# A change to a kernel

A Trainium2 kernel in raw Bass. Each change is traced through the code before it is run; then its result is given, and at the end why.

## The inputs

From the reference program:

~~~python
kernel_name = 'mk_hybrid_d1_jaxref_r4_5c9068'
~~~

The reference program's inputs, by name, type and shape:

~~~text
L0_attn_a_x: float32 [4, 1024, 256]
L0_attn_a_ln_gamma: float32 [256]
L0_attn_a_ln_beta: float32 [256]
L0_attn_a_w_qkv: float32 [256, 768]
L0_attn_a_b_qkv: float32 [768]
L0_attn_a_w_out: float32 [256, 256]
L0_attn_a_b_out: float32 [256]
L0_attn_b_Wk: float32 [64, 256]
L0_attn_b_Wv: float32 [64, 256]
L0_attn_b_Wq: float32 [64, 256]
L0_attn_b_Wo: float32 [256, 64]
L0_attn_b_ckw: float32 [64, 4]
L0_attn_b_ckb: float32 [64]
L0_attn_b_cvw: float32 [64, 4]
L0_attn_b_cvb: float32 [64]
L0_attn_b_cqw: float32 [64, 4]
L0_attn_b_cqb: float32 [64]
L0_attn_b_mW1: float32 [64, 64]
L0_attn_b_mW2: float32 [64, 64]
L0_attn_b_aW: float32 [64, 256]
L0_attn_b_ab: float32 [64]
L0_attn_b_eW: float32 [64, 256]
L0_attn_b_eb: float32 [64]
L0_attn_b_tW: float32 [64, 256]
L0_attn_b_tb: float32 [64]
L0_attn_b_norm_g: float32 [256]
L0_attn_b_gW: float32 [256, 256]
L0_attn_b_gb: float32 [256]
L0_ffn_weight: float32 [256, 256]
~~~

## The kernel

This version passes the check below. Parts that the changes do not touch are left out, as marked.

~~~python
from collections import namedtuple
from contextlib import ExitStack
import numpy as np
import concourse.bass as bass
from concourse import mybir
ALU = mybir.AluOpType
ACT = mybir.ActivationFunctionType
AX = mybir.AxisListType
F32 = mybir.dt.float32
F32R = mybir.dt.float32r
P = 128
B, T, C = 4, 1024, 256
TOK = B * T
H, HD = 16, 16
CH = C // P
CHUNK = 512
NCH = TOK // CHUNK
TPC = CHUNK // P
NT = TOK // P
# ... lines 20 to 24 left out
    def at(self, base):
        self.base, self.k = base, 0
# ... lines 27 to 34 left out
NCOLS = 20
# ... lines 36 to 39 left out
def moments(dve, steps, src, stats, mv, ready, passed):
    n = src.shape[1]
    for i in range(n):
        steps.did(dve.bn_stats(stats[:, i, :], src[:, i, :]))
    steps.settle()
    dve.sem_inc(passed, 1)
    for i in range(n):
        ins = dve.bn_aggr(mv[:, i, :], stats[:, i, :])
    ins.then_inc(ready, 1)
def normalise(dve, src, mv, rstd, dst, ready):
    n = src.shape[1]
    for i in range(n):
        ins = dve.tensor_scalar(dst[:, i, :], src[:, i, :], mv[:, i, 0:1], rstd[:, i:i + 1], ALU.subtract, ALU.mult)
    ins.then_inc(ready, 1)
SCALARS = (-0.5, LN_EPS, RMS_EPS, 1.0, 0.0)
S_MINUS_HALF, S_LN_EPS, S_RMS_EPS, S_ONE, S_ZERO = range(5)
def scalar(const, which, shape):
    col = const["scalars"][:, which:which + 1]
    for _ in shape[2:]:
        col = col.unsqueeze(len(col.shape))
    return col.to_broadcast(shape)
def inverse_deviation(pool, steps, var, const, tmp, rstd, ready):
    steps.did(pool.tensor_tensor(tmp, var, scalar(const, S_LN_EPS, tmp.shape), ALU.add))
    steps.settle()
    pool.tensor_tensor(rstd, tmp, scalar(const, S_MINUS_HALF, rstd.shape), ALU.pow).then_inc(ready, 1)
# ... lines 65 to 68 left out
KT = T // P
# ... lines 70 to 79 left out
def r32(ap):
    return ap.bitcast(F32R)
# ... lines 82 to 88 left out
    for qk, stack, part in ((0, stacks["q"], Q_PART), (1, stacks["k"], K_PART)):
# ... lines 90 to 93 left out
def project(nc, cols, rows, const, w, qk_parts, stacks, v_all, x_all, heads):
    with ExitStack() as ctx:
        def sb(name, shape, dt=F32):
            return ctx.enter_context(nc.sbuf_tensor("p1_" + name, shape, dt))
# ... lines 98 to 107 left out
        stats, mv = sb("stats", [P, NCH, TPC, 6]), sb("mv", [P, NCH, TPC, 2])
        ln_mul, ln_add = sb("ln_mul", [P, 2]), sb("ln_add", [P, 2])
        tmp, rstd = sb("var_eps", [P, NCH, 2, TPC]), sb("rstd", [P, NCH, 2, TPC])
# ... lines 111 to 124 left out
        own, passed, var_ready, rstd_ready, sums_ready = map(sem, ("vector_steps", "passed", "variance", "rstd", "gain_and_shift"))
        h_ready, hT_turned, hT_ready, x_taken = map(sem, ("h", "hT_in_psum", "hT", "x_plus_y"))
        qk_ready, hi_ready, lo_ready, v_ready, v_taken = map(sem, ("qk_in_psum", "hi", "lo", "v_in_psum", "v_taken"))
        parts_out = [[sem(f"parts_{j}_stored_{k}") for j in range(4)] for k in ("even", "odd")]
        x_c = w["x"].rearrange("(n i p) c -> n p i c", i=TPC, p=P)
# ... lines 130 to 161 left out
        def _(pool):
# ... lines 163 to 174 left out
            def deviation(n):
                pool.wait_ge(var_ready, n + 1)
                v = mv[:, n, :, 1].unsqueeze(1).to_broadcast([P, 2, TPC])
                wide = lambda ap: ap.unsqueeze(2).to_broadcast([P, 2, TPC])
                steps.did(pool.tensor_tensor(tmp[:, n], v, wide(ln_mul[:]), ALU.mult))
                steps.settle()
                steps.did(pool.tensor_tensor(tmp[:, n], tmp[:, n], wide(ln_add[:]), ALU.add))
                steps.settle()
                pool.tensor_tensor(rstd[:, n], tmp[:, n], scalar(const, S_MINUS_HALF, [P, 2, TPC]), ALU.pow).then_inc(rstd_ready, 1)
                pool.wait_ge(rstd_ready, n + 1)
                pool.tensor_tensor(gain[:, n], rstd[:, n, 0], scalar(const, S_ONE, [P, TPC]), ALU.add).then_inc(sums_ready, 1)
                steps.did(pool.tensor_tensor(tmp[:, n, 0], mv[:, n, :, 0], rstd[:, n, 0], ALU.mult))
                steps.settle()
                pool.tensor_tensor(shift[:, n], scalar(const, S_ZERO, [P, TPC]), tmp[:, n, 0], ALU.subtract).then_inc(sums_ready, 1)
# ... lines 189 to 200 left out
            for lo in (0, HALF):
                part = slice(lo, lo + HALF)
# ... lines 203 to 270 left out
                ternary.did(dve.tensor_scalar(const["ternary_scale"][:], small[:, 1:2], 1.0, None, ALU.mult))
# ... lines 272 to 301 left out
        def _(act):
# ... lines 303 to 312 left out
            def plus_y(n):
                act.wait_ge(sums_ready, 2 * n + 2)
                act.wait_ge(h_ready, n + 1)
                for i in range(TPC):
                    at = x_all[:, TPC * n + i]
# ... lines 318 to 407 left out
def load_heads(sp, oT, inverse, heads, n):
    b, half = divmod(n, T // CHUNK)
    at = slice(half * CHUNK, (half + 1) * CHUNK)
# ... lines 411 to 420 left out
def attend(nc, rows, const, x_all, qk_parts, stacks, v_all, oT, inverse, heads):
    with ExitStack() as ctx:
        def sb(name, shape, dt=F32):
            return ctx.enter_context(nc.sbuf_tensor(name, shape, dt))
        def sem(name):
            return ctx.enter_context(nc.semaphore("p2_" + name))
# ... lines 427 to 436 left out
        ps_o = ctx.enter_context(nc.psum_tensor("ps_o", [P, CHUNK], F32))
# ... lines 438 to 449 left out
        EXPS, UNITS = GH * QC * KT, QC * KT
        block = ctx.enter_context(nc.Block())
        @block.sync
        def _(sp):
# ... lines 454 to 461 left out
            def store(g, qc):
                sp.wait_ge(o_taken, QC * g + qc + 1)
                sp.dma_start(oT[bass.ds(g * P, P), qc * CHUNK:(qc + 1) * CHUNK], o_sb[qc][:]).then_inc(o_out[qc], 16)
# ... lines 465 to 498 left out
        def _(pool):
# ... lines 500 to 507 left out
            for n in range(NCH):
                at = x_all[:, TPC * n:TPC * n + TPC]
# ... lines 510 to 522 left out
        def _(act):
# ... lines 524 to 528 left out
            def group(g, u, first=False):
                for qc in range(QC):
                    for kt in range(KT):
                        n = UNITS * g + KT * qc + kt
                        act.wait_ge(pv_done, n)
                        at = UNITS * u + KT * qc + kt
# ... lines 535 to 654 left out
HALF = 64
LO, HI = slice(0, HALF), slice(HALF, P)
MC = 128
NM = T // MC
# ... lines 659 to 662 left out
def mix(ctx, nc, const, cols, oT, inverse, heads, x_all, gate_all, mem, states):
    def sb(name, shape, dt=F32):
        return ctx.enter_context(nc.sbuf_tensor("p3_" + name, shape, dt))
    def sem(name):
        return ctx.enter_context(nc.semaphore("p3_" + name))
    def two(name, shape):
        return [sb(f"{name}{s}", shape) for s in range(2)]
    w_out, w_t, w_p, w_gate = const["w_out"], const["ternary"], const["w_p"], const["w_gate"]
    o = heads["o"]
    hT, zT = two("hT", [P, CH, CHUNK]), two("zT", [P, CH, CHUNK])
    z, hid = sb("z", [P, TPC, C]), sb("hid", [P, TPC, C])
    stats, mv = sb("stats", [P, 2, 2, TPC, 6]), sb("mv", [P, 2, 2, TPC, 2])
    rstd, tmp = sb("rstd", [P, 2, 2, TPC]), sb("tmp", [P, 2, 2, TPC])
# ... lines 676 to 681 left out
    squares = sb("squares", [P, TPC, HALF])
    ab, C_, G, aqb = two("ab", [P, CHUNK]), two("C", [P, CHUNK]), two("G", [P, CHUNK]), two("aqb", [P, CHUNK])
# ... lines 684 to 688 left out
    ps_p = ctx.enter_context(nc.psum_tensor("p3_p", [P, 4, CHUNK], F32))
    w_ready, f_ready, gates_ready = map(sem, ("out_in_psum", "ffn_in_psum", "gates_in_psum"))
    x1_ready, x2_ready, gate_taken = map(sem, ("x1", "x2", "gates_taken"))
    var_z, rstd_z, z_ready, zT_turned, zT_ready = map(sem, ("var_z", "rstd_z", "z", "zT_in_psum", "zT"))
    var_h, rstd_h, h_ready, hT_turned, hT_ready = map(sem, ("var_h", "rstd_h", "hid", "hidT_in_psum", "hidT"))
# ... lines 694 to 702 left out
    own_z, own_h, own_c, own_s, own_p, passed = map(sem, (
# ... lines 704 to 707 left out
    def valid(n):
        return 0 <= n < NCH
    def on_sync(sp):
        def store_early(n):
            s, at = n % 2, slice(CHUNK * n, CHUNK * (n + 1))
# ... lines 713 to 715 left out
        def store_scans(n):
            s, at = n % 2, slice(CHUNK * n, CHUNK * (n + 1))
# ... lines 718 to 720 left out
        def store_late(n):
            s, at, tiles = n % 2, slice(CHUNK * n, CHUNK * (n + 1)), slice(TPC * n, TPC * (n + 1))
# ... lines 723 to 754 left out
    def last_terms(sp):
        tiles, at = slice(TPC * (NCH - 1), TPC * NCH), slice(CHUNK * (NCH - 1), CHUNK * NCH)
# ... lines 757 to 783 left out
    def on_gpsimd(pool):
        steps = Steps(pool, own_p)
        pool.memset(fz[LO], 0.0).then_inc(zeros_set, 1)
        for before, _, _, part in convolutions:
            pool.memset(before[0][part, 0:HALO], 0.0).then_inc(zeros_set, 1)
        def deviation(n, k, var_ready, ready):
            pool.wait_ge(var_ready, n + 1)
            inverse_deviation(pool, steps, mv[:, n % 2, k, :, 1], const, tmp[:, n % 2, k], rstd[:, n % 2, k], ready)
# ... lines 792 to 806 left out
    def on_scalar(act):
# ... lines 808 to 826 left out
        def oldest_taps(n):
            s = n % 2
            act.wait_ge(p_taken, 3 * n + 2)
            if s:
                for before, _, _, part in convolutions:
                    act.activation(before[1][part, 0:HALO], before[0][part, CHUNK:], ACT.Copy).then_inc(halo_set, 1)
# ... lines 833 to 837 left out
            for before, after, col, part in convolutions:
                act.activation(after[s][part], before[s][part, 0:CHUNK], ACT.Identity, bias=cols[part, col + 4:col + 5],
                               scale=cols[part, col:col + 1]).then_inc(pre_ready, 1)
# ... lines 841 to 843 left out
        def means(n):
# ... lines 845 to 848 left out
            act.activation(eta[s][:], ps_p[:, 0], ACT.Copy, scale=0.9, bias=0.05).then_inc(gate_ready, 1)
            act.wait_ge(mean_ready, 2 * n + 2)
            act.activation(keep[s][:], ps_p[:, 1], ACT.Copy, scale=-0.1, bias=1.0).then_inc(gate_ready, 1)
        def theta(n):
# ... lines 853 to 855 left out
            act.activation(small[n % 2][:, :, SMALL_THETA], ps_p[:, 1, 0:TPC], ACT.Copy, scale=0.02).then_inc(th_taken, 1)
        def keys_values(n):
# ... lines 858 to 866 left out
            act.activation(kT[:], kv[:, 0], ACT.Copy).then_inc(kv_taken, 1)
            act.wait_ge(kv_taken, n + 1)
            for i in range(TPC):
                act.activation(squares[:, i], kT[:, i], ACT.Square, scale=0.2,
                               accum_out=small[s][:, i, SMALL_K2:SMALL_K2 + 1]).then_inc(k2_ready, 1)
        def take_gates(n):
            for k in range(2):
                act.wait_ge(gates_ready, 2 * n + k + 1)
                act.activation(gate_all[:, TPC * n + 2 * k:TPC * n + 2 * k + 2], ps_a[:, k], ACT.Copy).then_inc(gate_taken, 1)
        def copy_zT(n):
            act.wait_ge(zT_turned, n + 1)
            if n > 1:
                act.wait_ge(f_ready, 2 * (n - 2) + 2)
            act.activation(zT[n % 2][:], ps_t[:], ACT.Identity, scale=const["ternary_scale"][:]).then_inc(zT_ready, 1)
        def copy_hT(n):
# ... lines 882 to 884 left out
            act.activation(hT[n % 2][:], ps_t[:], ACT.Copy).then_inc(hT_ready, 1)
# ... lines 886 to 903 left out
    def scan_keeps(dve, steps_s, n):
# ... lines 905 to 921 left out
        dve.tensor_copy(small[s][:, :, 3:4], fz[:, :, MC - 1:]).then_inc(scanned, 1)
    def products_of_keys(dve, n):
        s = n % 2
        dve.wait_ge(kq_ready, n + 1)
        dve.tensor_tensor(G[s][:], ps_p[:, 2], C_[s][:], ALU.mult).then_inc(g_ready, 1)
    def on_vector(dve):
        steps_z, steps_h, steps_c, steps_s = Steps(dve, own_z), Steps(dve, own_h), Steps(dve, own_c), Steps(dve, own_s)
        def add_out(n):
            for k in range(2):
                dve.wait_ge(w_ready, 2 * n + k + 1)
                dve.tensor_tensor(x_of(n, 2 * k, 2 * k + 2), x_of(n, 2 * k, 2 * k + 2), ps_a[:, k], ALU.add).then_inc(x1_ready, 1)
            dve.wait_ge(x1_ready, 2 * n + 2)
            moments(dve, steps_z, x_of(n), stats[:, n % 2, 0], mv[:, n % 2, 0], var_z, passed)
        def put_z(n):
            dve.wait_ge(rstd_z, n + 1)
            if n:
                dve.wait_ge(zT_turned, n)
            normalise(dve, x_of(n), mv[:, n % 2, 0], rstd[:, n % 2, 0], z, z_ready)
        def add_ffn(n):
            dve.wait_ge(z_ready, n + 1)
            for k in range(2):
                dve.wait_ge(f_ready, 2 * n + k + 1)
                dve.tensor_tensor(x_of(n, 2 * k, 2 * k + 2), x_of(n, 2 * k, 2 * k + 2), ps_a[:, k], ALU.add).then_inc(x2_ready, 1)
            dve.wait_ge(x2_ready, 2 * n + 2)
            moments(dve, steps_h, x_of(n), stats[:, n % 2, 1], mv[:, n % 2, 1], var_h, passed)
# ... lines 947 to 996 left out
    def on_tensor(pe):
        ident = const["ident"]
# ... lines 999 to 1003 left out
        def turn(src, done):
            for c in range(CH):
                for i in range(TPC):
                    ins = pe.transpose(ps_t[:, c, i * P:(i + 1) * P], src[:, i, c * P:(c + 1) * P], ident[:])
            ins.then_inc(done, 1)
# ... lines 1009 to 1018 left out
        def ffn_products(n):
            pe.wait_ge(zT_ready, n + 1)
# ... lines 1021 to 1033 left out
        def turn_z(n):
# ... lines 1035 to 1037 left out
            elif n:
                pe.wait_ge(zT_ready, n)
            turn(z, zT_turned)
        def turn_h(n):
            pe.wait_ge(h_ready, n + 1)
            if valid(n + 1):
                pe.wait_ge(zT_ready, n + 2)
# ... lines 1045 to 1059 left out
        def gate_means(n):
            pe.wait_ge(p_taken, 3 * n + 3)
            for j, part in enumerate((LO, HI)):
                pe.matmul(ps_p[:, j], const["mean"][part], sig_ea[part], start=True, stop=True).then_inc(mean_ready, 1)
# ... lines 1064 to 1103 left out
def remember(ctx, nc, const, rows, w, mem, x_all, gate_all, out, heads, start, m):
    def sb(name, shape, dt=F32):
        return ctx.enter_context(nc.sbuf_tensor("p4_" + name, shape, dt))
    def sem(name):
        return ctx.enter_context(nc.semaphore("p4_" + name))
    def two(name, shape):
        return [sb(f"{name}{s}", shape) for s in range(2)]
    def flat(tile, rows, width, at=0):
# ... lines 1112 to 1121 left out
    w_o, w_t = const["w_o"], const["ternary"]
    kF, aF, ws1, ws2 = start["kF"], start["aF"], [start["ws1"], flat(m.pre[0][0], B, P)], [start["ws2"], flat(m.pre[1][0], B, P)]
    eF, w2, rF = start["eF"], start["w2"], start["rF"]
    vF = [flat(m.sig_ea, B, MC), flat(m.sig_t, B, MC)]
    vT, kce, small = [m.vT[0], sb("vT1", [P, B, HALF])], [m.kce[0], sb("kce1", [P, B, P])], two("small", [P, B, 6])
    aqb, G, C_, ab = (halves(tile, B, MC) for tile in (m.zT[0], m.zT[1], m.hT[0], m.hT[1]))
    g1, g2 = ([blocks(ap, 2) for ap in halves(tile, B, P)] for tile in heads["o"])
    ace, mixer = (blocks(ap, 2) for ap in halves(heads["inverse"][0], B, P))
    sgF = flat(heads["inverse"][1], B, MC)
    sgT, aT = flat(heads["inverse"][1], B, HALF, B * MC), flat(heads["inverse"][1], B, HALF, B * MC + B * HALF)
    (ds, u), (eT, dz) = halves(m.G[0], B, HALF), halves(m.aqb[0], B, HALF)
    sq, sq_act = flat(m.kv_c[0], B, HALF), m.q_c[0].rearrange("p (j b n) -> p j b n", j=2, b=B)
# ... lines 1134 to 1140 stand in the diff
    NEAR = slice(0, B * HALF)
    def cols(b, n):
        return slice(b * n, (b + 1) * n)
    def split(ap):
        return ap.rearrange("p (b n) -> p b n", b=B)
    w_in, set0 = start["weights_loaded"], m.states_zeroed
    chain_in, out_in = ([sem(f"{k}{s}") for s in range(2)] for k in ("chain_terms", "output_terms"))
    z_ready, sg_ready, aF_ready, aT_ready = map(sem, ("z1_in_psum", "sigmoids_and_w2", "aF", "aT"))
    p_ready, e_ready, da_ready, slope_ready, lhs_ready = map(sem, ("predictions_in_psum", "eF_and_eT", "da_in_psum", "slope", "mixer_and_ace"))
    squares_a, squares_e, norm_ready, pow_ready, g_ready, st_ready, ws_ready = map(sem, (
        "a_norms", "e_norms", "gradient_norms", "inverse_norms", "gradients", "states_in_psum", "states"))
    z2_ready, sg2_ready, h_ready, ah_ready, G2_ready, hab_ready, r_ready, rF_ready = map(sem, (
        "z2_in_psum", "sigmoid_2", "h", "ah_in_psum", "G2", "h_scaled", "r_in_psum", "rF"))
    o_ready, ms_ready, rms_ready, gated, y_ready = map(sem, ("out_in_psum", "mean_squares", "inverse_rms", "gated", "y"))
    var_ready, rstd_ready, zn_ready, zT_turned, zT_ready, f_ready, x4_ready, x4_out = map(sem, (
        "variance", "rstd", "z", "zT_in_psum", "zT", "ffn_in_psum", "x4", "x4_stored"))
    zTlo_ready = sem("zT_lo")
    da_taken, passed, gate_ready = sem("da_taken"), sem("passed"), sem("gate_biased")
    NORM_STEPS, WEIGHTS = B + 2, 16 * 2
    own_n, own_s, own_p, own_v, own_a = map(sem, ("norm_steps", "stats_steps", "mean_square_steps", "variance_steps", "slope_steps"))
    out_c = out.rearrange("(b c p) n -> c p b n", b=B, p=P)
# ... lines 1162 to 1168 stand in the diff
            return m.rearrange("p (b c) n -> c p b n", b=B)[c]
        return m.rearrange("p (b c n) -> c p b n", b=B, c=NM)[c]
    def on_sync(sp):
        def load_chain(c):
            s = c % 2
            if c > 1:
                sp.wait_ge(ws_ready, 2 * (c - 1))
            kv = terms("kv", c)
            for dst, src in ((kF[s][LO], kv[LO]), (vF[s][HI], kv[HI]), (vT[s][:], terms("vT", c)), (kce[s][:], terms("kce", c)), (small[s][:], terms("small", c))):
                sp.dma_start(dst, src).then_inc(chain_in[s], 16)
        def load_out(c):
            s = c % 2
            if c > 1:
                sp.wait_ge(r_ready, c - 1)
            for dst, name in ((aqb, "aqb"), (G, "G"), (C_, "C"), (ab, "ab")):
                sp.dma_start(dst[s][:], terms(name, c)).then_inc(out_in[s], 16)
        def store(c):
            sp.wait_ge(x4_ready, 2 * c + 2)
            sp.dma_start(out_c[c], x_c[c]).then_inc(x4_out, 16)
# ... lines 1188 to 1190 left out
        sp.wait_ge(m.f_ready, 2 * NCH)
        sp.wait_ge(m.gates_ready, 2 * NCH)
        load_out(0)
        for c in STEPS:
            if c == NM // 2 - 1:
                m.stored(sp, 1)
            if valid(c + 1):
                load_chain(c + 1)
                load_out(c + 1)
            if c == 0:
# ... lines 1201 to 1207 stand in the diff
            for b in range(B):
                ins = fn(b)
            ins.then_inc(done, 1)
        def c1(c):
            s = c % 2
            pe.wait_ge(chain_in[s], 16 * 5 * (c // 2 + 1))
            if c:
                pe.wait_ge(ws_ready, 2 * c - 1)
                pe.wait_ge(da_taken, c)
            each(lambda b: pe.matmul(bank[0][LO, cols(b, MC)], ws1[s][:, b, 0:HALF], kF[s][:, b], start=True, stop=True), z_ready)
            each(lambda b: pe.matmul(bank[1][:, cols(b, HALF)], kF[s][:, b], ws1[s][:, b, 0:HALF], start=True, stop=True), z_ready)
            if c:
                pe.wait_ge(ws_ready, 2 * c)
            each(lambda b: pe.transpose(bank[2][:, cols(b, HALF)], ws2[s][LO, b], ident[LO, 0:HALF]), z_ready)
        def c2(c):
            s = c % 2
            pe.wait_ge(aF_ready, c + 1)
            each(lambda b: pe.matmul(bank[0][HI, cols(b, MC)], ws2[s][:, b, 0:HALF], aF[s][:, b], start=True, stop=True), p_ready)
            pe.wait_ge(sg_ready, 3 * c + 3)
            each(lambda b: pe.matmul(bank[2][:, cols(b, HALF)], aF[s][:, b], ws2[s][:, b, 0:HALF], start=True, stop=True), p_ready)
        def c3(c):
            pe.wait_ge(aT_ready, c + 1)
            pe.wait_ge(e_ready, 2 * c + 1)
            each(lambda b: pe.matmul(bank[1][:, cols(b, HALF)], eF[:, b], w2[:, b], start=True, stop=True), da_ready)
        def c4(c):
            s = c % 2
            pe.wait_ge(lhs_ready, c + 1)
            for j, (lhs, grad, state) in enumerate(((kce[s], g1[s], ws1[s]), (ace, g2[s], ws2[s]))):
                pe.wait_ge(g_ready, 2 * c + j + 1)
                for b in range(B):
                    o_b = bank[2 * j][:, cols(b, P)]
                    lhs_b = lhs[:, b] if j == 0 else lhs[:, b].rearrange("p a n -> p (a n)")
# ... lines 1240 to 1289 stand in the diff
        pe.wait_ge(set0, 10)
        pe.wait_ge(m.gate_ready, 2 * NCH)
        pe.wait_ge(m.th_taken, NCH)
        pe.wait_ge(m.hT_ready, NCH)
        pe.wait_ge(m.gate_taken, 2 * NCH)
        c1(0)
# ... lines 1296 to 1320 stand in the diff
            act.activation(sgF[LO], split(bank[0][LO]), ACT.Sigmoid).then_inc(sg_ready, 1)
            act.wait_ge(z_ready, 3 * c + 2)
            act.activation(sgT[:], split(bank[1][:, NEAR]), ACT.Sigmoid).then_inc(sg_ready, 1)
            act.wait_ge(z_ready, 3 * c + 3)
            act.activation(w2[HI], split(bank[2][HI, NEAR]), ACT.Copy).then_inc(sg_ready, 1)
        def squares(src, j, ready, count, done):
            act.wait_ge(ready, count)
            for b in range(B):
                act.activation(sq_act[:, j, b], src[:, b], ACT.Square, accum_out=norms[:, j, b:b + 1]).then_inc(done, 1)
        def c4(c):
# ... lines 1331 to 1368 stand in the diff
            return ap.to_broadcast([P, B, HALF])
        def slope(c):
            pool.wait_ge(sg_ready, 3 * c + 2)
            pool.tensor_tensor(u[:], sgT[:], scalar(const, S_ONE, u.shape), ALU.subtract).then_inc(own_a, 1)
            pool.wait_ge(own_a, 2 * c + 1)
            pool.wait_ge(aT_ready, c + 1)
            pool.tensor_tensor(u[:], u[:], aT[:], ALU.mult).then_inc(own_a, 1)
            pool.wait_ge(own_a, 2 * c + 2)
            if c:
                pool.wait_ge(da_taken, c)
            pool.tensor_tensor(ds[:], sgT[:], u[:], ALU.subtract).then_inc(slope_ready, 1)
        def left_sides(c):
# ... lines 1381 to 1383 left out
                pool.wait_ge(ws_ready, 2 * c)
            ident2 = const["ident2"][:].unsqueeze(1).to_broadcast([P, B, HALF])
            for j in range(2):
                pool.tensor_tensor(mixer[:, :, j], ident2, wide(small[s][:, :, 2 + j:3 + j]), ALU.mult)
            for j in range(2):
                ins = pool.tensor_tensor(ace[:, :, j], aT[:], wide(small[s][:, :, j:j + 1]), ALU.mult)
# ... lines 1390 to 1400 stand in the diff
            pool.tensor_tensor(gate_c[c], gate_c[c], rows[:, ROW_GB:ROW_GB + 1].to_broadcast([P, B, C]), ALU.add).then_inc(gate_ready, 1)
        def inverse_norms(c):
            pool.wait_ge(norm_ready, c + 1)
# ... lines 1404 to 1436 stand in the diff
            dve.wait_ge(sg_ready, 3 * c + 1)
            dve.tensor_tensor(aF[c % 2][LO], split(bank[0][LO]), sgF[LO], ALU.mult).then_inc(aF_ready, 1)
            dve.wait_ge(sg_ready, 3 * c + 2)
            if c:
                dve.wait_ge(lhs_ready, c)
                dve.wait_ge(squares_a, B * c)
            dve.tensor_tensor(aT[:], split(bank[1][:, NEAR]), sgT[:], ALU.mult).then_inc(aT_ready, 1)
        def c2(c):
            dve.wait_ge(p_ready, 2 * c + 1)
            dve.tensor_tensor(eF[HI], split(bank[0][HI]), vF[c % 2][HI], ALU.subtract).then_inc(e_ready, 1)
            dve.wait_ge(p_ready, 2 * c + 2)
# ... lines 1448 to 1456 stand in the diff
            norm_steps.at(NORM_STEPS * c)
            dve.wait_ge(squares_a, B * (c + 1))
            dve.wait_ge(squares_e, B * (c + 1))
            norm_steps.did(dve.scalar_tensor_tensor(out=norms[:, 2], in0=norms[:, 0], scalar=0.04, in1=norms[:, 1], op0=ALU.mult, op1=ALU.mult))
            dve.wait_ge(da_ready, c + 1)
            dve.wait_ge(slope_ready, c + 1)
            dve.tensor_tensor(dz[:], split(bank[1][:, NEAR]), ds[:], ALU.mult).then_inc(da_taken, 1)
            dve.wait_ge(da_taken, c + 1)
            norm_steps.settle()
            for b in range(B):
                norm_steps.did(dve.tensor_tensor_reduce(sq[:, b], dz[:, b], dz[:, b], small[s][:, b, SMALL_K2:SMALL_K2 + 1], norms[:, 2, b:b + 1],
                                                        ALU.mult, ALU.add, norms[:, 3, b:b + 1]))
            norm_steps.settle()
            dve.tensor_scalar(norms[:, 4], norms[:, 3], RMS_EPS ** 2, None, ALU.max).then_inc(norm_ready, 1)
            if valid(c - 3):
                lower_zT(c - 3)
            dve.wait_ge(pow_ready, c + 1)
            norm_steps.did(dve.scalar_tensor_tensor(out=factor[:], in0=norms[:, 5], scalar=1.0, in1=small[s][:, :, SMALL_THETA], op0=ALU.min, op1=ALU.mult))
            norm_steps.settle()
# ... lines 1476 to 1540 stand in the diff
        def sb(name, shape):
            return ctx.enter_context(nc.sbuf_tensor("p4_" + name, shape, F32))
        start = {k: [sb(f"{k}{i}", [P, B, MC]) for i in range(2)] for k in ("kF", "aF")}
        start.update(ws1=sb("ws1", [P, B, P]), ws2=sb("ws2", [P, B, P]), eF=sb("eF", [P, B, MC]), w2=sb("w2", [P, B, HALF]), rF=sb("rF", [P, B, MC]))
        start["weights_loaded"] = ctx.enter_context(nc.semaphore("p4_weights_loaded"))
        states = (start["ws1"][HI], start["ws2"][HI], start["kF"][0][HI], start["kF"][1][HI], start["aF"][0][HI], start["aF"][1][HI],
                  start["eF"][LO], start["w2"][LO], start["rF"][HI], const["w_o"][HI])
        first = mix(ctx, nc, const, cols, oT, inverse, heads, x_all, gate_all, mem, states)
# ... lines 1549 to 1551 left out
        def _(sp):
            for tile, name in ((start["ws1"], "m1T"), (start["ws2"], "m2T")):
                sp.dma_start(tile[LO].rearrange("p b (j n) -> p (b j) n", j=2),
                             w[name].unsqueeze(1).to_broadcast([HALF, 2 * B, HALF])).then_inc(start["weights_loaded"], 16)
# ... lines 1556 to 1573 left out
def build(nc, t, out):
    with ExitStack() as ctx:
        def sb(name, shape, dt=F32):
            return ctx.enter_context(nc.sbuf_tensor(name, shape, dt))
        def dram(name, shape, dt=F32):
            return nc.dram_tensor(name, shape, dt).ap()
        cols, rows, x_all = sb("cols", [P, NCOLS]), sb("rows", [P, 4, C]), sb("x_all", [P, NT, C])
        const = {"ident": sb("ident", [P, P]), "minus_ident": sb("minus_ident", [P, P]), "ident2": sb("ident2", [P, HALF]),
                 "zeros": sb("zeros", [P, MC]), "mean": sb("mean", [P, P]), "scalars": sb("scalars", [P, len(SCALARS)]),
                 "ab_init": sb("ab_init", [P, 1]), "signed_mean": sb("signed_mean", [P, 1]), "ternary": sb("ternary", [P, CH, C]), "ternary_scale": sb("ternary_scale", [P, 1]),
                 "w_out": sb("w_out", [P, CH, C]), "w_p": sb("w_p", [P, CH, 3 * P]), "w_gate": sb("w_gate", [P, CH, C]), "w_o": sb("w_o", [P, C])}
        qk_parts = dram("qk_parts", (2, B * C, PARTS, T))
        oT, inverse = dram("oT", (NG * P, T)), dram("inverse_sums", (B * H, T))
        heads = {"o": [sb(f"heads{i}", [P, CH, CHUNK]) for i in range(2)], "inverse": [sb(f"inverse{i}", [P, CH, CHUNK]) for i in range(2)],
                 "loaded": [ctx.enter_context(nc.semaphore(f"heads{i}_loaded")) for i in range(2)],
                 "divided": ctx.enter_context(nc.semaphore("heads_divided"))}
# ... lines 1590 to 1600 left out
def lay_out(inp):
# ... lines 1602 to 1606 left out
    cols = np.zeros((P, NCOLS), np.float32)
    for v, at in ((attn("ln_gamma"), COL_GAMMA), (attn("ln_beta"), COL_BETA), (attn("b_qkv")[:2 * C], COL_BQK)):
        cols[:, at:at + v.size // P] = v.reshape(-1, P).T
    for part, at, n in ((LO, COL_KV, "ck"), (HI, COL_KV, "cv"), (LO, COL_Q, "cq")):
        cols[part, at:at + 4] = memo(n + "w")
        cols[part, at + 4] = memo(n + "b")
    for part, at, n in ((LO, COL_GATE_B, "eb"), (HI, COL_GATE_B, "ab"), (HI, COL_THETA_B, "tb")):
        cols[part, at] = memo(n)
# ... lines 1615 to 1632 left out
~~~

## The check

Each version is built for the chip and then run in the instruction-level simulator with its race detector on. The run must end, and the outputs must be finite and agree with the reference within bounds. A version can fail by a data race, a semaphore race, a deadlock, NaN or inf, wrong values, a read of memory that it has not written, or a refusal by the build. The simulator fills memory that was never written with NaN and refuses most reads of bytes that still belong to an earlier tile.

## Change 1, to the kernel above

~~~diff
--- before.py
+++ after.py
@@ -1134,7 +1134,8 @@
     sg2, h, hab, G2 = (flat(tile, B, MC) for tile in (m.eta[0], m.keep[0], m.ab[0], m.C_[0]))
     z, junk = m.z, m.hid
     zT, zT_lo = sb("zT", [P, CH, B * P]), sb("zT_lo", [P, CH, B * P])
-    norms, factor, ms = sb("norms", [P, 6, B]), sb("factor", [P, B]), sb("ms", [P, 3, B])
+    norms, factor = sb("norms", [P, 6, B]), sb("factor", [P, B])
+    ms, ms_last = sb("ms", [P, 3, B]), sb("ms_last", [P, 3, B])
     stats, mv, rstd, tmp = sb("stats", [P, B, 6]), sb("mv", [P, B, 2]), sb("rstd", [P, B]), sb("tmp", [P, B])
     bank = [m.ps_p[:, 0], m.ps_p[:, 1], m.ps_t[:, 0], m.ps_t[:, 1]]
     ps_o, ps_g = m.ps_a, m.ps_p[:, 2:4]
@@ -1162,7 +1163,25 @@
     x_c, gate_c = ([a[:].rearrange("p (b c) n -> p c b n", b=B)[:, c] for c in range(NM)] for a in (x_all, gate_all))
     def valid(c):
         return 0 <= c < NM
-    STEPS = range(NM + 3)
+    LAST = NM - 1
+    HB = B // 2
+    STEPS = range(NM)
+    def part(tile, k):
+        return tile if k is None else tile[:, HB * k:HB * (k + 1)]
+    def batches(k):
+        return range(B) if k is None else range(HB * k, HB * (k + 1))
+    def upto(c, k):
+        return c + 1 + (k or 0)
+    def hidden_ps(k):
+        return split(bank[3][:]) if k is None else bank[3 - k][:, 0:HB * MC].rearrange("p (b n) -> p b n", b=HB)
+    def out_ps(c):
+        return m.ps_p[:, 0:2].rearrange("p k (a n) -> p k a n", a=2) if c == LAST - 1 else ps_o
+    def ffn_ps(c):
+        return m.ps_p[:, 0:2] if c == LAST - 1 else ps_g
+    def ms_of(c):
+        return ms_last if c == LAST else ms
+    def turned_ps(c, k):
+        return ffn_ps(c) if k is None else ps_g[:, k].rearrange("p (g n) -> p g n", g=CH)
     def terms(name, c):
         m = mem[name]
         if len(m.shape) == 3:
@@ -1201,7 +1220,12 @@
                 m.last_terms(sp)
             if valid(c - 3):
                 store(c - 3)
-        sp.wait_ge(x4_out, 16 * NM)
+        store(LAST - 2)
+        store(LAST - 1)
+        for k in range(2):
+            sp.wait_ge(x4_ready, 2 * LAST + k + 1)
+            sp.dma_start(part(out_c[LAST], k), part(x_c[LAST], k)).then_inc(x4_out, 16)
+        sp.wait_ge(x4_out, 16 * (NM + 1))
     def on_tensor(pe):
         ident = const["ident"]
         def each(fn, done):
@@ -1240,50 +1264,58 @@
                     pe.matmul(o_b, lhs_b, grad[:, b].rearrange("p a n -> p (a n)"), start=True, stop=False)
                     ins = pe.matmul(o_b, mixer[:, b].rearrange("p a n -> p (a n)"), state[:, b], start=False, stop=True)
                 ins.then_inc(st_ready, 1)
-        def o1(c):
+        def o1(c, k=None):
             s = c % 2
             pe.wait_ge(out_in[s], 16 * 4 * (c // 2 + 1))
             pe.wait_ge(rF_ready, c)
             pe.wait_ge(g_ready, 2 * c + 2)
-            for b in range(B):
-                o_b = bank[3][:, cols(b, MC)]
-                pe.matmul(o_b, g1[s][:, b].rearrange("p a n -> p (a n)"), G[s][:, b], start=True, stop=False)
-                ins = pe.matmul(o_b, ws1[s][:, b], aqb[s][:, b], start=False, stop=True)
+            for i, b in enumerate(batches(k)):
+                pe.matmul(hidden_ps(k)[:, i], g1[s][:, b].rearrange("p a n -> p (a n)"), G[s][:, b], start=True, stop=False)
+                ins = pe.matmul(hidden_ps(k)[:, i], ws1[s][:, b], aqb[s][:, b], start=False, stop=True)
             ins.then_inc(z2_ready, 1)
-        def o2(c):
-            pe.wait_ge(h_ready, c + 1)
-            each(lambda b: pe.matmul(bank[3][:, cols(b, MC)], aF[c % 2][:, b], h[:, b], start=True, stop=True), ah_ready)
-        def o3(c):
+        def o2(c, k=None):
+            pe.wait_ge(h_ready, upto(c, k))
+            for i, b in enumerate(batches(k)):
+                ins = pe.matmul(hidden_ps(k)[:, i], aF[c % 2][:, b], h[:, b], start=True, stop=True)
+            ins.then_inc(ah_ready, 1)
+        def o3(c, k=None):
             s = c % 2
-            pe.wait_ge(G2_ready, c + 1)
-            pe.wait_ge(hab_ready, c + 1)
-            for b in range(B):
-                o_b = bank[3][LO, cols(b, MC)]
-                pe.matmul(o_b, g2[s][:, b, 0], G2[:, b], start=True, stop=False)
-                ins = pe.matmul(o_b, ws2[s][:, b, 0:HALF], hab[:, b], start=False, stop=True)
+            pe.wait_ge(G2_ready, upto(c, k))
+            pe.wait_ge(hab_ready, upto(c, k))
+            for i, b in enumerate(batches(k)):
+                pe.matmul(hidden_ps(k)[LO, i], g2[s][:, b, 0], G2[:, b], start=True, stop=False)
+                ins = pe.matmul(hidden_ps(k)[LO, i], ws2[s][:, b, 0:HALF], hab[:, b], start=False, stop=True)
             ins.then_inc(r_ready, 1)
-        def o4(c):
-            pe.wait_ge(rF_ready, c + 1)
-            pe.wait_ge(gated, c)
-            each(lambda b: pe.matmul(ps_o[:, b // 2, b % 2], rF[:, b], w_o[:], start=True, stop=True), o_ready)
-        def turn(c):
-            pe.wait_ge(zn_ready, c + 1)
+        def o4(c, k=None):
+            pe.wait_ge(rF_ready, upto(c, k))
+            if c == LAST:
+                pe.wait_ge(gated, LAST - 1)
+            elif c < LAST - 1:
+                pe.wait_ge(gated, c)
+            for b in batches(k):
+                ins = pe.matmul(out_ps(c)[:, b // 2, b % 2], rF[:, b], w_o[:], start=True, stop=True)
+            ins.then_inc(o_ready, 1)
+        def turn(c, k=None):
+            pe.wait_ge(zn_ready, upto(c, k))
             if c == 0:
                 pe.wait_ge(m.g_ready, NCH)
                 pe.wait_ge(m.kv_taken, NCH)
-            pe.wait_ge(x4_ready, 2 * c)
+            if c == LAST - 1:
+                pe.wait_ge(gated, c + 1)
+            else:
+                pe.wait_ge(x4_ready, 2 * (c if c < LAST else LAST - 1))
             for g in range(CH):
-                for b in range(B):
-                    ins = pe.transpose(ps_g[:, g, cols(b, P)], z[:, b, g * P:(g + 1) * P], ident[:])
+                for i, b in enumerate(batches(k)):
+                    ins = pe.transpose(turned_ps(c, k)[:, g, cols(i, P)], z[:, b, g * P:(g + 1) * P], ident[:])
             ins.then_inc(zT_turned, 1)
-        def ffn(c):
-            pe.wait_ge(zT_ready, c + 1)
-            pe.wait_ge(zTlo_ready, c + 1)
-            for b in range(B):
-                for k, part in enumerate((zT, zT_lo)):
+        def ffn(c, k=None):
+            pe.wait_ge(zT_ready, upto(c, k))
+            pe.wait_ge(zTlo_ready, upto(c, k))
+            for b in batches(k):
+                for j, rows_j in enumerate((zT, zT_lo)):
                     for g in range(CH):
-                        ins = pe.matmul(ps_g[:, b // 2, cols(b % 2, C)], r32(part[:, g, cols(b, P)]), r32(w_t[:, g]),
-                                        start=k == 0 and g == 0, stop=k == 1 and g == CH - 1)
+                        ins = pe.matmul(ffn_ps(c)[:, b // 2, cols(b % 2, C)], r32(rows_j[:, g, cols(b, P)]), r32(w_t[:, g]),
+                                        start=j == 0 and g == 0, stop=j == 1 and g == CH - 1)
                 if b % 2:
                     ins.then_inc(f_ready, 1)
         pe.wait_ge(w_in, WEIGHTS)
@@ -1296,25 +1328,38 @@
         for c in STEPS:
             if valid(c - 1):
                 o1(c - 1)
-            if valid(c):
-                c2(c)
+            c2(c)
             if valid(c - 1):
                 o2(c - 1)
-            if valid(c):
-                c3(c)
+            c3(c)
             if valid(c - 3):
                 turn(c - 3)
             if valid(c - 1):
                 o3(c - 1)
-            if valid(c - 1) and not valid(c):
-                o4(c - 1)
             if valid(c - 3):
                 ffn(c - 3)
             if valid(c + 1):
                 c4(c)
                 c1(c + 1)
-            if valid(c - 1) and valid(c):
-                o4(c - 1)
+                if valid(c - 1):
+                    o4(c - 1)
+        o1(LAST, 0)
+        o1(LAST, 1)
+        o4(LAST - 1)
+        o2(LAST, 0)
+        o2(LAST, 1)
+        o3(LAST, 0)
+        o3(LAST, 1)
+        o4(LAST, 0)
+        o4(LAST, 1)
+        turn(LAST - 2)
+        ffn(LAST - 2)
+        turn(LAST - 1)
+        turn(LAST, 0)
+        ffn(LAST - 1)
+        turn(LAST, 1)
+        ffn(LAST, 0)
+        ffn(LAST, 1)
     def on_scalar(act):
         def c1(c):
             act.wait_ge(z_ready, 3 * c + 1)
@@ -1331,38 +1376,50 @@
             for j, state in enumerate((ws1, ws2)):
                 act.wait_ge(st_ready, 2 * c + j + 1)
                 act.activation(state[1 - c % 2][:], split(bank[2 * j][:]), ACT.Copy).then_inc(ws_ready, 1)
-        def sigmoid2(c):
-            act.wait_ge(z2_ready, c + 1)
-            act.activation(sg2[:], split(bank[3][:]), ACT.Sigmoid).then_inc(sg2_ready, 1)
-        def r_out(c):
-            act.wait_ge(r_ready, c + 1)
-            act.activation(rF[LO], split(bank[3][LO]), ACT.Copy).then_inc(rF_ready, 1)
-        def mean_squares(c):
-            act.wait_ge(o_ready, c + 1)
+        def sigmoid2(c, k=None):
+            act.wait_ge(z2_ready, upto(c, k))
+            act.activation(part(sg2, k), hidden_ps(k), ACT.Sigmoid).then_inc(sg2_ready, 1)
+        def r_out(c, k=None):
+            act.wait_ge(r_ready, upto(c, k))
+            act.activation(part(rF[LO], k), hidden_ps(k)[LO], ACT.Copy).then_inc(rF_ready, 1)
+        def mean_squares(c, k=None):
+            act.wait_ge(o_ready, upto(c, k))
             if c:
-                act.wait_ge(ms_ready, B * c)
-            for b in range(B):
-                act.activation(junk[:, b], ps_o[:, b // 2, b % 2], ACT.Square, scale=C ** -0.5,
-                               accum_out=ms[:, 0, b:b + 1]).then_inc(ms_ready, 1)
-        def copy_zT(c):
-            act.wait_ge(zT_turned, c + 1)
-            act.activation(r32(zT[:]), ps_g[:], ACT.Identity, scale=const["ternary_scale"][:]).then_inc(zT_ready, 1)
+                act.wait_ge(ms_ready, B * c + HB * (k or 0))
+            for b in batches(k):
+                act.activation(junk[:, b], out_ps(c)[:, b // 2, b % 2], ACT.Square, scale=C ** -0.5,
+                               accum_out=ms_of(c)[:, 0, b:b + 1]).then_inc(ms_ready, 1)
+        def copy_zT(c, k=None):
+            act.wait_ge(zT_turned, upto(c, k))
+            if c > LAST - 2:
+                act.wait_ge(f_ready, 2 * c)
+            at = slice(0, B * P) if k is None else cols(k, HB * P)
+            act.activation(r32(zT[:, :, at]), turned_ps(c, k), ACT.Identity, scale=const["ternary_scale"][:]).then_inc(zT_ready, 1)
         for c in STEPS:
-            if valid(c):
-                c1(c)
-                squares(aT, 0, aT_ready, c + 1, squares_a)
+            c1(c)
+            squares(aT, 0, aT_ready, c + 1, squares_a)
             if valid(c - 2):
                 mean_squares(c - 2)
             if valid(c - 1):
                 sigmoid2(c - 1)
-            if valid(c):
-                squares(eT, 1, e_ready, 2 * c + 2, squares_e)
+            squares(eT, 1, e_ready, 2 * c + 2, squares_e)
             if valid(c - 3):
                 copy_zT(c - 3)
             if valid(c - 1):
                 r_out(c - 1)
             if valid(c + 1):
                 c4(c)
+        sigmoid2(LAST, 0)
+        sigmoid2(LAST, 1)
+        mean_squares(LAST - 1)
+        r_out(LAST, 0)
+        r_out(LAST, 1)
+        mean_squares(LAST, 0)
+        mean_squares(LAST, 1)
+        copy_zT(LAST - 2)
+        copy_zT(LAST - 1)
+        copy_zT(LAST, 0)
+        copy_zT(LAST, 1)
         act.wait_ge(ws_ready, 2 * (NM - 1))
     def on_gpsimd(pool):
         def wide(ap):
@@ -1390,11 +1447,11 @@
             ins.then_inc(lhs_ready, 1)
         def power(src, dst, done):
             pool.tensor_tensor(dst, src, scalar(const, S_MINUS_HALF, [P, B]), ALU.pow).then_inc(done, 1)
-        def scale_h(c):
-            pool.wait_ge(h_ready, c + 1)
+        def scale_h(c, k=None):
+            pool.wait_ge(h_ready, upto(c, k))
             if c:
                 pool.wait_ge(r_ready, c)
-            pool.tensor_tensor(hab[:], h[:], ab[c % 2][:], ALU.mult).then_inc(hab_ready, 1)
+            pool.tensor_tensor(part(hab, k), part(h, k), part(ab[c % 2], k), ALU.mult).then_inc(hab_ready, 1)
         def bias_gate(c):
             if valid(c + 1):
                 pool.wait_ge(g_ready, 2 * (c + 1) + 2)
@@ -1404,33 +1461,43 @@
             power(norms[:, 4], norms[:, 5], pow_ready)
         def inverse_rms(c):
             pool.wait_ge(ms_ready, B * (c + 1))
-            if c:
+            ms_c = ms_of(c)
+            if 0 < c < LAST:
                 pool.wait_ge(gated, c)
-            pool.tensor_tensor(ms[:, 1], ms[:, 0], scalar(const, S_RMS_EPS, [P, B]), ALU.add).then_inc(own_p, 1)
+            pool.tensor_tensor(ms_c[:, 1], ms_c[:, 0], scalar(const, S_RMS_EPS, [P, B]), ALU.add).then_inc(own_p, 1)
             pool.wait_ge(own_p, c + 1)
-            power(ms[:, 1], ms[:, 2], rms_ready)
-        def deviation(c):
-            pool.wait_ge(var_ready, c + 1)
-            variance_steps.at(c)
-            inverse_deviation(pool, variance_steps, mv[:, :, 1], const, tmp[:], rstd[:], rstd_ready)
+            power(ms_c[:, 1], ms_c[:, 2], rms_ready)
+        def deviation(c, k=None):
+            pool.wait_ge(var_ready, upto(c, k))
+            if c > LAST - 2:
+                pool.wait_ge(zn_ready, c)
+            variance_steps.at(upto(c, k) - 1)
+            inverse_deviation(pool, variance_steps, part(mv[:, :, 1], k), const, part(tmp[:], k), part(rstd[:], k), rstd_ready)
         variance_steps = Steps(pool, own_v)
         for c in STEPS:
             if valid(c - 3):
                 deviation(c - 3)
-            if valid(c):
-                slope(c)
-            if valid(c + 1) and valid(c):
+            slope(c)
+            if valid(c + 1):
                 left_sides(c)
             if valid(c - 2):
                 inverse_rms(c - 2)
             if valid(c - 1):
                 scale_h(c - 1)
-            if valid(c):
-                inverse_norms(c)
+            inverse_norms(c)
             if c == 0:
                 m.memory_terms(pool, NCH - 1)
             if valid(c - 1):
                 bias_gate(c - 1)
+        scale_h(LAST, 0)
+        scale_h(LAST, 1)
+        bias_gate(LAST)
+        inverse_rms(LAST - 1)
+        deviation(LAST - 2)
+        inverse_rms(LAST)
+        deviation(LAST - 1)
+        deviation(LAST, 0)
+        deviation(LAST, 1)
     def on_vector(dve, scan_steps):
         norm_steps, stat_steps = Steps(dve, own_n), Steps(dve, own_s)
         def c1(c):
@@ -1448,9 +1515,10 @@
             if c:
                 dve.wait_ge(squares_e, B * c)
             dve.tensor_tensor(eT[:], split(bank[2][:, NEAR]), vT[c % 2][:], ALU.subtract).then_inc(e_ready, 1)
-        def lower_zT(c):
-            dve.wait_ge(zT_ready, c + 1)
-            dve.scalar_tensor_tensor(out=r32(zT_lo[:]), in0=ps_g[:], scalar=const["ternary_scale"][:], in1=zT[:],
+        def lower_zT(c, k=None):
+            dve.wait_ge(zT_ready, upto(c, k))
+            at = slice(0, B * P) if k is None else cols(k, HB * P)
+            dve.scalar_tensor_tensor(out=r32(zT_lo[:, :, at]), in0=turned_ps(c, k), scalar=const["ternary_scale"][:], in1=zT[:, :, at],
                                      op0=ALU.mult, op1=ALU.subtract).then_inc(zTlo_ready, 1)
         def c3(c):
             s = c % 2
@@ -1476,65 +1544,87 @@
             for src, dst in ((dz, g1), (eT, g2)):
                 dve.tensor_tensor(dst[s][:], src[:].unsqueeze(2).to_broadcast([P, B, 2, HALF]),
                                   factor[:].unsqueeze(2).unsqueeze(3).to_broadcast([P, B, 2, HALF]), ALU.mult).then_inc(g_ready, 1)
-        def o1(c):
-            dve.wait_ge(sg2_ready, c + 1)
+        def o1(c, k=None):
+            dve.wait_ge(sg2_ready, upto(c, k))
             if c:
                 dve.wait_ge(hab_ready, c)
-            dve.tensor_tensor(h[:], split(bank[3][:]), sg2[:], ALU.mult).then_inc(h_ready, 1)
-        def o2(c):
-            dve.wait_ge(ah_ready, c + 1)
-            dve.tensor_tensor(G2[:], split(bank[3][:]), C_[c % 2][:], ALU.mult).then_inc(G2_ready, 1)
-        def add_output(c):
+            dve.tensor_tensor(part(h, k), hidden_ps(k), part(sg2, k), ALU.mult).then_inc(h_ready, 1)
+        def o2(c, k=None):
+            dve.wait_ge(ah_ready, upto(c, k))
+            dve.tensor_tensor(part(G2, k), hidden_ps(k), part(C_[c % 2], k), ALU.mult).then_inc(G2_ready, 1)
+        def scale_output(c, k=None):
             dve.wait_ge(rms_ready, c + 1)
             dve.wait_ge(gate_ready, c + 1)
-            stat_steps.at(2 * B * c)
-            for b in range(B):
-                ins = dve.scalar_tensor_tensor(out=gate_c[c][:, b], in0=ps_o[:, b // 2, b % 2], scalar=ms[:, 2, b:b + 1], in1=gate_c[c][:, b],
+            for b in batches(k):
+                ins = dve.scalar_tensor_tensor(out=gate_c[c][:, b], in0=out_ps(c)[:, b // 2, b % 2], scalar=ms_of(c)[:, 2, b:b + 1], in1=gate_c[c][:, b],
                                                op0=ALU.mult, op1=ALU.mult)
             ins.then_inc(gated, 1)
-            dve.wait_ge(gated, c + 1)
-            dve.tensor_tensor(x_c[c], x_c[c], gate_c[c], ALU.add).then_inc(y_ready, 1)
-        def statistics(c):
-            stat_steps.at(B * c)
-            dve.wait_ge(y_ready, c + 1)
+        def add_output(c, k=None):
+            dve.wait_ge(gated, upto(c, k))
+            dve.tensor_tensor(part(x_c[c], k), part(x_c[c], k), part(gate_c[c], k), ALU.add).then_inc(y_ready, 1)
+        def statistics(c, k=None):
+            stat_steps.at(B * c + HB * (k or 0))
+            dve.wait_ge(y_ready, upto(c, k))
             if c:
                 dve.wait_ge(zn_ready, c)
-            moments(dve, stat_steps, x_c[c], stats, mv, var_ready, passed)
-        def put_z(c):
-            dve.wait_ge(rstd_ready, c + 1)
+            moments(dve, stat_steps, part(x_c[c], k), part(stats, k), part(mv, k), var_ready, passed)
+        def put_z(c, k=None):
+            dve.wait_ge(rstd_ready, upto(c, k))
             if c:
                 dve.wait_ge(zT_turned, c)
-            normalise(dve, x_c[c], mv, rstd, z, zn_ready)
-        def add_ffn(c):
-            for k in range(2):
-                dve.wait_ge(f_ready, 2 * c + k + 1)
-                x_k = x_c[c][:, 2 * k:2 * k + 2]
-                dve.tensor_tensor(x_k, x_k, ps_g[:, k].rearrange("p (a n) -> p a n", a=2), ALU.add).then_inc(x4_ready, 1)
+            normalise(dve, part(x_c[c], k), part(mv, k), part(rstd, k), part(z, k), zn_ready)
+        def add_ffn(c, k=None):
+            for i in range(2) if k is None else (k,):
+                dve.wait_ge(f_ready, 2 * c + i + 1)
+                x_k = x_c[c][:, 2 * i:2 * i + 2]
+                dve.tensor_tensor(x_k, x_k, ffn_ps(c)[:, i].rearrange("p (a n) -> p a n", a=2), ALU.add).then_inc(x4_ready, 1)
         for c in STEPS:
-            if valid(c):
-                c1(c)
+            c1(c)
             if valid(c - 3):
                 put_z(c - 3)
             if valid(c - 1):
                 o1(c - 1)
-            if valid(c):
-                c2(c)
+            c2(c)
             if valid(c - 1):
                 o2(c - 1)
-            if valid(c):
-                c3(c)
-                if c == 0:
-                    m.scan_keeps(dve, scan_steps, NCH - 1)
-                    m.products_of_keys(dve, NCH - 1)
-                if valid(c - 3):
-                    add_ffn(c - 3)
-            elif valid(c - 3):
-                lower_zT(c - 3)
+            c3(c)
+            if c == 0:
+                m.scan_keeps(dve, scan_steps, NCH - 1)
+                m.products_of_keys(dve, NCH - 1)
+            if valid(c - 3):
+                add_ffn(c - 3)
             if valid(c - 2):
-                add_output(c - 2)
-                statistics(c - 2)
-            if not valid(c) and valid(c - 3):
-                add_ffn(c - 3)
+                scale_output(c - 2)
+                if valid(c + 1):
+                    add_output(c - 2)
+                    statistics(c - 2)
+        o1(LAST, 0)
+        o1(LAST, 1)
+        o2(LAST, 0)
+        o2(LAST, 1)
+        add_output(LAST - 2)
+        statistics(LAST - 2)
+        scale_output(LAST - 1)
+        put_z(LAST - 2)
+        scale_output(LAST, 0)
+        add_output(LAST - 1)
+        lower_zT(LAST - 2)
+        statistics(LAST - 1)
+        scale_output(LAST, 1)
+        add_output(LAST, 0)
+        add_output(LAST, 1)
+        put_z(LAST - 1)
+        statistics(LAST, 0)
+        statistics(LAST, 1)
+        add_ffn(LAST - 2)
+        put_z(LAST, 0)
+        lower_zT(LAST - 1)
+        put_z(LAST, 1)
+        lower_zT(LAST, 0)
+        lower_zT(LAST, 1)
+        add_ffn(LAST - 1)
+        add_ffn(LAST, 0)
+        add_ffn(LAST, 1)
     return Remember(on_sync, on_gpsimd, on_scalar, on_vector, on_tensor)
 def mix_and_remember(nc, const, cols, rows, w, oT, inverse, heads, x_all, gate_all, mem, out):
     with ExitStack() as ctx:
~~~

### Trace

1. Hunks in order, with B=4, NM=8, LAST=7, HB=2.
 - `ms_last` [P,3,4] is added (48 bytes a partition).
 - `STEPS` shrinks to range(8). Helpers `part`, `batches`, `upto`, `hidden_ps`, `out_ps`, `ffn_ps`, `ms_of`, `turned_ps` appear.
 - SP: stores 5 and 6, then two half stores. The final wait becomes 16·9.
 - PE: `o1`..`o4`, `turn` and `ffn` take a half index k. A tail is written out, and `o4(6)` leaves the loop.
 - ACT, Pool, DVE: the same halving and explicit tails. `add_output` is split into `scale_output` and `add_output`.
 - PSUM moves: chunk 7 hidden halves use bank[3] and bank[2]; chunk 6 output and FFN use `m.ps_p[:, 0:2]` (bank[0], bank[1]); chunk 7 transposes use one bank of `ps_g` per half.

2. Chunks 0 to 5 in the loop. With k None, `upto(c)` is c+1, `hidden_ps` is all of bank[3], `out_ps` is `ps_o` and `ffn_ps` is `ps_g`. First trip c=0: `c2`, `c3`, `c4`, `c1(1)`. Trip c=4: `o1(3)`, `turn(1)`, `ffn(1)`, `o4(3)` with `gated` 3, unchanged. Trip c=7: `o1(6)`, `c2(7)`, `o2(6)`, `c3(7)`, `turn(4)`, `o3(6)`, `ffn(4)`. DVE ends that trip with `scale_output(5)`, which makes `gated` 6; `add_output(5)` is deferred.

3. Is bank[2] free when `o1(7,1)` writes it? Its last users are the transpose and product of chunk 7, read by ACT into `w2` and by DVE into `eT`. `c2(7)` waits `sg_ready` 24. `pe.wait_ge(g_ready, 2 * c + 2)` is 16, and g2 is made from `eT` after DVE has waited for `squares_e`, which needs `e_ready` 16. Both readers are done. Bank[3] is covered by `rF_ready` 7, after `r_out(6)`.

4. The halves of chunk 7. `z2_ready`, `sg2_ready`, `h_ready`, `ah_ready`, `hab_ready`, `G2_ready`, `r_ready` and `rF_ready` each reach 7 after chunk 6, then 8 and 9. The waits are `upto(7,0)`=8 and `upto(7,1)`=9. Each half rewrites its bank only after the DVE read of the former contents: `o2` waits `h_ready`, `o3` waits `G2_ready` and `hab_ready`. ACT's sigmoid read precedes because DVE waited `sg2_ready`. `hab` is protected by `r_ready` 7, `h` by `hab_ready` 7 and by `ah_ready` 7, already waited for.

5. `o4(6)` drops its `gated` wait. Are bank[0] and bank[1] free? It follows `o1(7,*)` on PE, which held for `g_ready` 16. That implies `dz` has read bank[1]; `aF_ready` 8 and `e_ready` 15 cover bank[0], and `sgF`, `sgT` were awaited by DVE. They are free.

6. The dropped wait also guarded `ms[:, 0]`: `mean_squares(6)` overwrites it while Pool's `inverse_rms(5)` may still read it. Pool waits `own_p` 6 after that read, then issues `inverse_norms(7)`, whose `pow_ready` 8 precedes `g_ready` 16 and hence `o4(6)` and `o_ready` 7. The read is complete. `ms[:, 2]` is rewritten only after `gated` 6, by the `0 < c < LAST` branch.

7. Does rF survive until `o4(6)` has read it? `r_out(7,0)` waits `r_ready` 8, given by `o3(7,0)`, queued behind `o4(6)` on PE. The Trainium skill states that matmuls start and complete in program order, so the read is finished.

8. `o4(7,0)` and `o4(7,1)` write one bank each of `ps_a`, after `pe.wait_ge(gated, LAST - 1)` = 6, that is after `scale_output(5)`. `o_ready` goes 7, 8, 9. `mean_squares(7,0)` reads bank 0 of `ps_a` while PE may write bank 1, so no bank is shared. Its waits on `ms_ready` are 28 and 30. `inverse_rms(7)` waits 32, so all four columns of `ms_last[:, 0]` exist; rows 1 and 2 are written before they are read. It needs no `gated` wait, as `ms_last` has no former reader.

9. Step counters. `statistics` uses bases 20, 24, 28, 30 and counts 4, 4, 2, 2, so `own_s` ends at 32. `variance_steps.at(upto - 1)` gives 5, 6, 7, 8, one step each. The removed `stat_steps.at(2 * B * c)` made no step. `own_p` reaches 8 with wait c+1. `gated` goes 7, 8, 9, and the last three `add_output` calls wait 7, 8, 9; all increments come from DVE's FIFO queue.

10. Could the tails deadlock?
 - DVE: `statistics(5)` gives `var_ready` 6. `scale_output(6)` needs `rms_ready` 7: Pool `inverse_rms(6)`, ACT `mean_squares(6)`, PE `o4(6)`, all reachable.
 - `put_z(5)` needs `deviation(5)`, next on Pool. `scale_output(7,0)` needs `inverse_rms(7)`, hence `r_out(7,1)`, which rests on DVE's earlier `o2(7,1)`.
 - `lower_zT(5)` needs `copy_zT(5)` and `turn(5)`: `zn_ready` 6 and `x4_ready` 10, both given.
 - `statistics(6)` feeds `deviation(6)`, then `put_z(6)` (`zT_turned` 6), then `turn(6)` (`zn_ready` 7, `gated` 7).
 - `add_ffn(5)` needs `ffn(5)`, ahead of `turn(6)` on PE. `put_z(7,0)` needs `zT_turned` 7, from `turn(6)`. `turn(7,0)` needs `zn_ready` 8 and `x4_ready` 12.
 - `ffn(6)` needs `lower_zT(6)`, which follows `put_z(7,0)`. `turn(7,1)` needs `put_z(7,1)`, whose `zT_turned` wait is 7. No cycle remains.

11. `zT` and `zT_lo` are single buffers. `copy_zT(6)` waits `f_ready` 12 and both halves of chunk 7 wait 14, so `ffn(6)` has read both tensors before either is overwritten; `lower_zT` follows through `zT_ready`. `copy_zT(5)` relies on `zT_turned` 6, behind `ffn(4)` on PE. `ffn(7,0)` writes `ps_g[:, 0]` after `zT_ready` 8 and `zTlo_ready` 8; DVE's half 1 reads the other bank.

12. `turn(6)` into bank[0]/bank[1] omits `x4_ready`, but `gated` 7 follows both readers of the output there. `add_ffn(6)` reads the same banks after `f_ready` 13 and 14, and nobody writes them again. `turn(7,0)` into `ps_g` waits `x4_ready` 12, after `add_ffn(5)`.

13. `rstd`, `mv` and z: `deviation(7,k)` waits `zn_ready` 7, after `put_z(6)`; the halves are disjoint. `statistics(7,k)` also waits `zn_ready` 7. `put_z(7,1)` writes z[:, 2:4], already turned by `turn(6)`.

14. Shapes: `turned_ps(7,k)` is [P,2,256], matching `zT[:, :, at]`; FFN columns `cols(b, P)` match that order. Matmul groups in one bank run one after another, so a `start` clears only finished groups. DVE has one PSUM input each time, and Pool has none. The stores give 7+2 DMAs, equal to 16·9; `x4_ready` ends at 16.

15. Weighing: no fault was found in hazards, counts or order. The riskiest access is chunk 6's output in bank[0]/bank[1] without a `gated` wait, closed by `pe.wait_ge(g_ready, 2 * c + 2)` in `o1(7)`. The total SBUF space cannot be formed, but growth is 48 bytes. The forecast is a pass.

Verdict before the run: it passes the check (chance of passing: 88 in 100).

### Result

The version passed the check. It also gave the right result on a Trainium2 chip.

## Why change 1 passed

A near version failed with a data race:

~~~text
RaceCondition: Single-core race (core 0)
WRITE(p4_ms) without proper synchronization with prior op READ(p4_ms) which is Pool instruction #288, but this WRITE is only synchronized with Pool instructions through #286.
Prior Instruction I-12246 :  PL TensorTensor wait:S[p4_gated]>=6 out=[dt.float32@p4_ms_set+4:[[12, 128], [1, 4]]] in=[dt.float32@p4_ms_set:[[12, 128], [1, 4]], dt.float32@scalars_set+2:[[5, 128], [0, 4]]] op=AluOpType.add  update:S[p4_mean_square_steps]++1
[cut]
~~~

From that version to this one:

~~~diff
--- before.py
+++ after.py
@@ -1135,5 +1135,6 @@
     z, junk = m.z, m.hid
     zT, zT_lo = sb("zT", [P, CH, B * P]), sb("zT_lo", [P, CH, B * P])
-    norms, factor, ms = sb("norms", [P, 6, B]), sb("factor", [P, B]), sb("ms", [P, 3, B])
+    norms, factor = sb("norms", [P, 6, B]), sb("factor", [P, B])
+    ms, ms_last = sb("ms", [P, 3, B]), sb("ms_last", [P, 3, B])
     stats, mv, rstd, tmp = sb("stats", [P, B, 6]), sb("mv", [P, B, 2]), sb("rstd", [P, B]), sb("tmp", [P, B])
     bank = [m.ps_p[:, 0], m.ps_p[:, 1], m.ps_t[:, 0], m.ps_t[:, 1]]
@@ -1178,4 +1179,6 @@
     def ffn_ps(c):
         return m.ps_p[:, 0:2] if c == LAST - 1 else ps_g
+    def ms_of(c):
+        return ms_last if c == LAST else ms
     def turned_ps(c, k):
         return ffn_ps(c) if k is None else ps_g[:, k].rearrange("p (g n) -> p g n", g=CH)
@@ -1386,5 +1389,5 @@
             for b in batches(k):
                 act.activation(junk[:, b], out_ps(c)[:, b // 2, b % 2], ACT.Square, scale=C ** -0.5,
-                               accum_out=ms[:, 0, b:b + 1]).then_inc(ms_ready, 1)
+                               accum_out=ms_of(c)[:, 0, b:b + 1]).then_inc(ms_ready, 1)
         def copy_zT(c, k=None):
             act.wait_ge(zT_turned, upto(c, k))
@@ -1459,9 +1462,10 @@
         def inverse_rms(c):
             pool.wait_ge(ms_ready, B * (c + 1))
-            if c:
+            ms_c = ms_of(c)
+            if 0 < c < LAST:
                 pool.wait_ge(gated, c)
-            pool.tensor_tensor(ms[:, 1], ms[:, 0], scalar(const, S_RMS_EPS, [P, B]), ALU.add).then_inc(own_p, 1)
+            pool.tensor_tensor(ms_c[:, 1], ms_c[:, 0], scalar(const, S_RMS_EPS, [P, B]), ALU.add).then_inc(own_p, 1)
             pool.wait_ge(own_p, c + 1)
-            power(ms[:, 1], ms[:, 2], rms_ready)
+            power(ms_c[:, 1], ms_c[:, 2], rms_ready)
         def deviation(c, k=None):
             pool.wait_ge(var_ready, upto(c, k))
@@ -1553,5 +1557,5 @@
             dve.wait_ge(gate_ready, c + 1)
             for b in batches(k):
-                ins = dve.scalar_tensor_tensor(out=gate_c[c][:, b], in0=out_ps(c)[:, b // 2, b % 2], scalar=ms[:, 2, b:b + 1], in1=gate_c[c][:, b],
+                ins = dve.scalar_tensor_tensor(out=gate_c[c][:, b], in0=out_ps(c)[:, b // 2, b % 2], scalar=ms_of(c)[:, 2, b:b + 1], in1=gate_c[c][:, b],
                                                op0=ALU.mult, op1=ALU.mult)
             ins.then_inc(gated, 1)
~~~

The riskiest place is the mean-square buffer of chunk 7. Besides `rF_ready`, PE's `o4(7,0)` waits only for `pe.wait_ge(gated, LAST - 1)`, value 6, which follows `inverse_rms(5)` but not `inverse_rms(6)`. The kernel before the change waited `pe.wait_ge(gated, c)`, value 7, before chunk 7's output. `gated` 7 follows `rms_ready` 7, so Pool had finished with chunk 6.

The line that keeps this right is `return ms_last if c == LAST else ms`. ACT's `mean_squares(7,0)` then writes a buffer that Pool is not still reading.

The near version had only `ms`. Its message names the reader, a Pool add from `p4_ms` that waits `S[p4_gated]>=6`. That is `inverse_rms(6)`. The printed part of the message does not name the writer, but the `accum_out=ms[:, 0, b:b + 1]` of `mean_squares` is the only write to the row that this add reads, so the writer is `mean_squares` of chunk 7. The counts fit: the tail issues two `scale_h` instructions, `bias_gate(7)`, then this add, #288. PE's `o3(7,1)` waits for the second `scale_h`, so the writer is ordered through #286.

The rule comes from the code and the message: a write needs a wait chain that includes each last reader on another engine. The near version's effect on a chip is not run.

The trace in hindsight. The forecast was right. Step 8 decided the case: "`ms_last` has no former reader", with `ms_ready` waits of 28 and 30 before the full 32. Step 6 closes the same hazard one chunk earlier: Pool's `own_p` 6 comes before `inverse_norms(7)`, and `g_ready` 16 holds back `o4(6)`. Recounting holds for the bank waits, the `own_s` end of 32, the variance bases 5 to 8, and `x4_ready` 16 with stores 16·9.



Step 15 names chunk 6's banks as the riskiest access. The near version shows that the tightest place was chunk 7's `ms`, which step 8 had closed. The SBUF total rests on left-out allocations; the result settles that doubt and the deadlock question.

To carry over. When a change weakens a wait so that a later chunk starts earlier, list every buffer the old value guarded, small statistics tiles included. Check that each one's last reader on another engine is still in the writer's wait chain or that the writer has its own buffer.
